# A change to a kernel

A Trainium2 kernel in raw Bass. Each change is traced through the code before it is run; then its result is given, and at the end why.

## The inputs

From the reference program:

~~~python
kernel_name = 'mk_vit_tower_d2_tok_img1024_r4_a0db8c'
~~~

The reference program's inputs, by name, type and shape:

~~~text
x: float32 [16, 3, 96, 96]
L0_tok_W_lin: float32 [256, 768]
L0_tok_b_lin: float32 [256]
L0_tok_class_token: float32 [1, 1, 256]
L0_tok_position_embeddings: float32 [1, 37, 256]
L0_attn_norm1_w: float32 [256]
L0_attn_norm2_w: float32 [256]
L0_attn_g_wq: float32 [256, 256]
L0_attn_g_kv_down: float32 [256, 64]
L0_attn_g_k_up: float32 [64, 64]
L0_attn_g_v_up: float32 [64, 64]
L0_attn_g_wo: float32 [256, 256]
L0_attn_l_wq: float32 [256, 256]
L0_attn_l_wk: float32 [256, 64]
L0_attn_l_wv: float32 [256, 64]
L0_attn_l_wo: float32 [256, 256]
L0_ffn_gate_w: float32 [32, 256]
L0_ffn_gate_bias: float32 [32]
L0_ffn_expert_gate: float32 [32, 128, 256]
L0_ffn_expert_up: float32 [32, 128, 256]
L0_ffn_expert_down: float32 [32, 256, 128]
L0_ffn_shared_gate: float32 [256, 256]
L0_ffn_shared_up: float32 [256, 256]
L0_ffn_shared_down: float32 [256, 256]
L1_attn_qkv_w: float32 [768, 256]
L1_attn_qkv_b: float32 [768]
L1_attn_out_w: float32 [256, 256]
L1_attn_out_b: float32 [256]
L1_ffn_w1: float32 [1024, 256]
L1_ffn_b1: float32 [1024]
L1_ffn_w2: float32 [256, 1024]
L1_ffn_b2: float32 [256]
~~~

## The kernel

This version passes the check below. Parts that the changes do not touch are left out, as marked.

~~~python
from contextlib import ExitStack
import concourse.bass as bass
from concourse import mybir
B = 16
PATCH, GRID = 16, 6
S = GRID * GRID + 1
T = B * S
D = 256
P = 128
C = D // P
KT = 3 * PATCH * PATCH // P
HEADS, KVH, HD = 16, 4, 16
LAT = 64
HALF = T // 2
HB = B // 2
PAIRS = B // 2
EP = 64
ROWS = 64 + S
TP = 640
HALFPOS = HEADS // 2
G4 = HEADS // KVH
VP = 2 * HD
EC = HEADS * S
EXPERTS, TOPK, GROUPS, PER_GROUP = 32, 8, 4, 8
SHARED = 2
UNITS = EXPERTS + SHARED
INNER = 128
EW = 3 * D
TT = 5
FF = 1024
FC = FF // P
DVE_CHUNKS, ACT_CHUNKS, POOL_CHUNKS = (4, 5), 4, (6, 7)
ROUTED_SCALING = 2.5
LN_EPS, RMS_EPS = 1e-5, 1e-6
START_BUSY = 16
BUSY = ((7, (0, 4, 14)), (0, (5, 0, 10)), (3, (5, 4, 8)), (7, (6, 4, 14)), (3, (5, 4, 10)))
LEAD = 3
QK_UNITS = ((0, 0), (1, 0), (2, 0), (2, 1), (0, 1), (1, 1))
ACT_VARIANTS = 4
QP, MIN_RANGE = 127.0, 1e-6
ROUND = 1.5 * 2.0 ** 23
CONST_COLS, VEC_COLS = {}, {}
def _columns(table, widths):
    at = 0
    for name, width in widths:
        table[name] = (at, at + width)
        at += width
    return at
NCONST = _columns(CONST_COLS, [
    ("ident", P), ("mean", P), ("headmean", P), ("swap", P), ("ones", P), ("pairs", P), ("pair_ones", VP), ("minus_ident", S),
    ("cos_g", S), ("sin_g", S), ("cos_l", S), ("sin_l", S), ("onehot8", 8),
    ("tie", 16)])
NVEC = _columns(VEC_COLS, [
    ("pos", C * S), ("base", C * S), ("norm1", C), ("norm2", C), ("qkv_b", 6), ("out_b", C),
    ("b1", FC), ("b2", C), ("gate_bias", EXPERTS)])
NBF = P + S + UNITS
def program(nc, x, w_lin, consts, consts_bf, vecs, g_wq, g_down, g_k, g_v, g_wo, l_wq, l_wk, l_wv, l_wo,
            gate_w, experts, qkv_w, out_w, w1, w2, out):
    f32, f32r, bf16 = mybir.dt.float32, mybir.dt.float32r, mybir.dt.bfloat16
    ALU, ACT, AX = mybir.AluOpType, mybir.ActivationFunctionType, mybir.AxisListType
    with ExitStack() as ctx:
        def sb(name, shape, dt=f32):
            return ctx.enter_context(nc.sbuf_tensor(name, shape, dt))
        def sem(name):
            return ctx.enter_context(nc.semaphore(name))
        region = sb("region", [P, KT * (T + D)])
        patches = region[:, 0:KT * T].rearrange("p (k t) -> p k t", k=KT)
        w_lin_sb = region[:, KT * T:KT * (T + D)].rearrange("p (k d) -> p k d", k=KT)
        hid = region[:, 0:FC * T].rearrange("p (c t) -> p c t", c=FC)
        cst = sb("cst", [P, NCONST])
        cstb = sb("cstb", [P, NBF], bf16)
# ... lines 72 to 74 left out
        gk_sb = sb("gk_sb", [LAT, P])
        gv_sb = sb("gv_sb", [LAT, KVH * HD])
        lk_sb = sb("lk_sb", [P, C, P])
        lv_sb = sb("lv_sb", [P, C, KVH * HD])
        V4 = PAIRS * KVH * VP
        OT = G4 * PAIRS * S
        wo_sb = region[:, OT + V4:OT + V4 + 2 * G4 * D].rearrange("p (b g d) -> p b g d", b=2, g=G4)
        gate_sb = sb("gate_sb", [P, C, EXPERTS])
        qkv_sb = sb("qkv_sb", [P, C, 3 * D])
        outw_sb = sb("outw_sb", [P, C, D])
        w1_sb = sb("w1_sb", [P, C * FF])
        w2_sb = sb("w2_sb", [P, FC * D])
        w1q = sb("w1q", [P, C, FF], bf16)
        w2q = sb("w2q", [P, FC, D], bf16)
        posb = sb("posb", [P, C, S])
        h = sb("h", [P, C, T])
# ... lines 91 to 101 left out
        PAIRCOLS = C * 8 * 2 * S
# ... lines 103 to 107 left out
        V16 = PAIRS * HEADS * 2 * (HD + 1)
        v16 = region[:, 0:V16].rearrange("p (q h b d) -> p q h b d", q=PAIRS, h=HEADS, b=2)
# ... lines 110 to 117 left out
        on = sb("on", [P, 2, 2, P])
# ... lines 119 to 140 left out
        NRING = 4
# ... lines 142 to 144 left out
        wh = [split_all[:, i * EW:(i + 1) * EW] for i in range(NRING)]
        wl = [split_all[:, (NRING + i) * EW:(NRING + i + 1) * EW] for i in range(NRING)]
        pairs_r = split_all[:, 0:P]
        sg, gu, act = ra, rb, rt
        ah = sb("ah", [P, 2, HALF], f32r)
        al = sb("al", [P, 2, HALF], f32r)
# ... lines 151 to 156 left out
        inv = sb("inv", [P, 4])
# ... lines 158 to 163 left out
        psum = ctx.enter_context(nc.psum_tensor("psum", [P, 8, 512], f32))
        ps = [psum[:, i, :] for i in range(8)]
        def const(name, rows=P):
            a, b = CONST_COLS[name]
            return cst[0:rows, a:b]
        def vector(name):
            a, b = VEC_COLS[name]
            return vec[:, a:b]
# ... lines 172 to 174 left out
        def half(hf):
            return slice(hf * HALF, (hf + 1) * HALF)
        def image(b):
            return slice(b * S, (b + 1) * S)
# ... lines 179 to 186 left out
        s_vz = sem("zeros_and_ones_beside_the_values_ready")
# ... lines 188 to 220 left out
        s_wo = sem("attention_projected")
# ... lines 222 to 228 left out
        s_wsh = sem("expert_high_parts_ready")
        s_wsl = sem("expert_low_parts_ready")
# ... lines 231 to 234 left out
        s_ah = sem("activation_high_part_ready")
# ... lines 236 to 253 left out
        s_sc = sem("scales_ready")
        s_wqt = sem("ffn_weight_scaled")
        s_wq = sem("ffn_weights_quantised")
# ... lines 257 to 272 left out
        NPROJ = 3 * 2
        def cent_count(n, hf):
            return 2 * {0: 0, 2: 1, 3: 2, 4: 3}[n] + hf + 1
        def score_bank(a, p):
            return 4 + 2 * (p % 2) if a < 2 else 6
        def variants(engine, dst, src, p, c):
            shape = [P, 8, 2 * S]
            return engine.tensor_tensor(dst[:, p % 2, c, :, :],
                                        src[:, c, 2 * p * S:2 * (p + 1) * S].unsqueeze(1).broadcast_to(shape),
                                        const("onehot8").unsqueeze(2).broadcast_to(shape), ALU.mult)
        @block.sync
        def _(sp):
# ... lines 285 to 289 left out
            sp.dma_start(lv_sb[:], l_wv).then_inc(s_attn_w[1], 16)
            sp.dma_start(w1_sb[:], w1).then_inc(s_ffw, 16)
            sp.dma_start(w2_sb[:], w2).then_inc(s_ffw, 16)
            sp.wait_ge(s_tok, 2)
            sp.dma_start(wo_sb, g_wo).then_inc(s_wo_w, 16)
            sp.dma_start(gate_sb[:], gate_w).then_inc(s_moe_w, 16)
            sp.dma_start(qkv_sb[:], qkv_w).then_inc(s_moe_w, 16)
            sp.dma_start(outw_sb[:], out_w).then_inc(s_moe_w, 16)
            sp.wait_ge(s_wo, 2)
            sp.dma_start(wo_sb, l_wo).then_inc(s_wo_w, 16)
            sp.wait_ge(s_s, 2 * PAIRS)
            for i in range(NRING):
                sp.dma_start(ring[i], experts[i, :, :]).then_inc(s_ring[i], 16)
            with sp.Fori(1, UNITS // NRING) as r:
                for i in range(NRING):
                    sp.wait_ge(s_wsh, r * NRING + (i + 1 - NRING))
                    sp.wait_ge(s_wsl, r * NRING + (i + 1 - NRING))
                    sp.dma_start(ring[i],
                                 experts[bass.ds(r * NRING + i, 1), :, :].rearrange("a p n -> (a p) n"))\
                        .then_inc(s_ring[i], 16)
            for u in range(UNITS - UNITS % NRING, UNITS):
                i = u % NRING
                sp.wait_ge(s_wsh, u + 1 - NRING)
                sp.wait_ge(s_wsl, u + 1 - NRING)
                sp.dma_start(ring[i], experts[u, :, :]).then_inc(s_ring[i], 16)
            for hf in range(2):
                sp.wait_ge(s_fin, 2 * hf + 1)
                sp.dma_start(out[:, 0, half(hf)], x0[:, 0, half(hf)]).then_inc(s_out, 16)
            sp.wait_ge(s_out, 64)
        @block.gpsimd
        def _(pool):
            nc.gpsimd.memset(eps[:, 0:1], LN_EPS).then_inc(s_init, 1)
            nc.gpsimd.memset(eps[:, 1:2], RMS_EPS * LN_EPS / (1.0 + RMS_EPS)).then_inc(s_init, 1)
            nc.gpsimd.memset(eps[:, 2:3], RMS_EPS).then_inc(s_init, 1)
            nc.gpsimd.memset(xn[:, :, T:TP], 0.0).then_inc(s_init, 1)
            nc.gpsimd.memset(latent[:, T:TP], 0.0).then_inc(s_init, 1)
            nc.gpsimd.memset(qt[:, :, T:TP], 0.0).then_inc(s_init, 1)
            nc.gpsimd.memset(e[:, :, EC:], 1.0).then_inc(s_init, 1)
            def norm_weighted(n, weight):
                src = x0 if n == 1 else xc
                for hf in range(2):
                    if n == 1:
                        pool.wait_ge(s_x0, 2 + hf + 1)
                    else:
                        pool.wait_ge(s_cent, cent_count(n, hf))
                    for c in range(C):
                        ins = nc.gpsimd.tensor_scalar(xn[:, c, half(hf)], src[:, c, half(hf)],
                                                      weight[:, c:c + 1], 0.0, ALU.mult, ALU.add)
                    ins.then_inc(s_xw, 1)
            def rope_sums(a):
                for u in range(NPROJ):
                    n = a * NPROJ + u
                    pool.wait_ge(s_rope, n + 1)
                    if n >= 2:
                        pool.wait_ge(s_qk, n - 1)
                    nc.gpsimd.tensor_tensor(rt[:, u % 2, :], ra[:, u % 2, :], rb[:, u % 2, :], ALU.add)\
                        .then_inc(s_rsum, 1)
                    pool.wait_ge(s_rsum, n + 1)
                    pool.wait_ge(s_qars, n + 1)
                    nc.gpsimd.tensor_tensor(rt[:, u % 2, :], rt[:, u % 2, :], rs[:, u % 2, :], ALU.mult)\
                        .then_inc(s_rscaled, 1)
            pool.wait_ge(s_tok, 2)
            nc.gpsimd.memset(region[:, OT:OT + V4], 0.0).then_inc(s_vz, 1)
            norm_weighted(0, vector("norm1"))
            rope_sums(0)
            norm_weighted(1, vector("norm2"))
            rope_sums(1)
            def low_part(u, i):
                pool.wait_ge(s_wsh, u + 1)
                nc.gpsimd.tensor_tensor(wl[i], ring[i], wh[i].bitcast(f32), ALU.subtract)\
                    .then_inc(s_wsl, 1)
            def activation_low_part(n, j):
                pool.wait_ge(s_ah, n + 1)
                nc.gpsimd.tensor_tensor(al[:, j, :], act[:, j, :], ah[:, j, :].bitcast(f32), ALU.subtract)\
                    .then_inc(s_alp, 1)
            low_part(0, 0)
            low_part(1, 1)
            activation_low_part(0, 0)
            low_part(2, 2)
            activation_low_part(1, 1)
            activation_low_part(2, 0)
            low_part(3, 3)
            activation_low_part(3, 1)
            with pool.Fori(1, UNITS // NRING) as r:
                for i in range(NRING):
                    low_part(r * NRING + i, i)
            for u in range(UNITS - UNITS % NRING, UNITS):
                low_part(u, u % NRING)
            pool.wait_ge(s_sc, 1)
            for k, (w, wq_) in enumerate(((w1_sb, w1q), (w2_sb, w2q))):
                nc.gpsimd.tensor_scalar(w[:], w[:], inv[:, k:k + 1], ROUND, ALU.mult, ALU.add).then_inc(s_wqt, 1)
            for k, (w, wq_) in enumerate(((w1_sb, w1q), (w2_sb, w2q))):
                pool.wait_ge(s_wqt, k + 1)
                nc.gpsimd.tensor_scalar(wq_[:].rearrange("p c n -> p (c n)"), w[:], 1.0, -ROUND, ALU.mult, ALU.add)\
                    .then_inc(s_wq, 1)
            nc.gpsimd.memset(region[:, 0:V16], 0.0).then_inc(s_vz, 1)
            pool.wait_ge(s_vz, 2)
            for b in range(2):
                nc.gpsimd.memset(v16[64 * b:64 * b + S, :, :, b, HD:HD + 1], 1.0).then_inc(s_vz, 1)
            pool.wait_ge(s_vz, 4)
            pool.wait_ge(s_qkev, 4)
            for p in range(PAIRS):
                if p >= 2:
                    pool.wait_ge(s_s, 2 * PAIRS + p - 1)
                for c in range(C):
                    ins = variants(nc.gpsimd, qvar, qt, p, c)
                    if c == C - 1:
                        ins.then_inc(s_qvar, 1)
            pool.wait_ge(s_sc, 5)
            for i, ch in enumerate(POOL_CHUNKS):
                nc.gpsimd.tensor_scalar(hid[:, ch, :], hid[:, ch, :], inv[:, 3:4], ROUND, ALU.mult, ALU.add)\
                    .then_inc(s_hqs, 1)
                pool.wait_ge(s_hqs, i + 1)
                nc.gpsimd.tensor_scalar(hidq[:, ch, :], hid[:, ch, :], 1.0, -ROUND, ALU.mult, ALU.add)\
                    .then_inc(s_hqp, 1)
        @block.scalar
        def _(act_e):
            own = [0]
            def link(ins):
                own[0] += 1
                ins.then_inc(s_act_own, 1)
                act_e.wait_ge(s_act_own, own[0])
            for k in range(LEAD):
                act_e.dma_start(w_lin_sb[:, k, :], w_lin[:, k, :]).then_inc(s_x[k], 16)
            act_e.dma_start(cst[:], consts).then_inc(s_cst, 16)
            act_e.dma_start(vec[:], vecs).then_inc(s_cst, 16)
            act_e.dma_start(nt[:, 0:NBF], consts_bf).then_inc(s_cst, 16)
# ... lines 417 to 424 left out
            def load_table(func):
                k = warmed[0]
                warmed[0] += 1
                nc.scalar.activation(spare[:, k:k + 1], eps[:, 0:1], func)
            def norm(n, mean=True, eps_at=0):
                load_table(ACT.Abs_reciprocal_sqrt)
                for hf in range(2):
                    if mean:
                        act_e.wait_ge(s_cent, cent_count(n, hf))
                        src = xc
                    else:
                        act_e.wait_ge(s_x0, 2 + hf + 1)
                        src = x0
                    nc.scalar.activation(sq[:, :, half(hf)], src[:, :, half(hf)], ACT.Square).then_inc(s_sq, 1)
                for hf in range(2):
                    act_e.wait_ge(s_var, 2 * n + hf + 1)
                    nc.scalar.activation(ars[:, half(hf)], ps[2 + hf][:, 0:HALF], ACT.Abs_reciprocal_sqrt,
                                         bias=eps[:, eps_at:eps_at + 1]).then_inc(s_ars, 1)
            def layer_norm_scale(hf):
                act_e.wait_ge(s_xn, hf + 1)
                nc.scalar.activation(var[:, half(hf)], ps[2 + hf][:, 0:HALF], ACT.Copy)
                nc.scalar.activation(ars0[:, half(hf)], ps[2 + hf][:, 0:HALF], ACT.Abs_reciprocal_sqrt,
                                     bias=eps[:, 0:1]).then_inc(s_ars, 1)
            def latent_copied(hf):
                act_e.wait_ge(s_lat, hf + 1)
                nc.scalar.activation(latent[:, half(hf)], ps[2 + hf][0:LAT, 0:HALF], ACT.Copy).then_inc(s_latv, 1)
            def key_variants(a, hf):
                act_e.wait_ge(s_qk, a * NPROJ + QK_UNITS.index((2, hf)) + 1)
                if a == 1:
                    act_e.wait_ge(s_s, PAIRS)
                for g in range(ACT_VARIANTS):
                    ins = nc.scalar.activation(km[:, g // 4, g % 4, half(hf)], sq[:, 0, half(hf)], ACT.Copy,
                                               scale=const("onehot8")[:, g:g + 1])
                ins.then_inc(s_km, 1)
# ... lines 459 to 482 left out
            def outputs_copied(g):
                act_e.wait_ge(s_ott, 2 * g + 2)
                src = ps[2 + g % 2][:].rearrange("p (i w) -> p i w", i=4)
                for c in range(C):
                    dst = ot[:, c, 4 * g * S:4 * (g + 1) * S].rearrange("p (i s) -> p i s", i=4)
                    ins = nc.scalar.activation(dst, src[:, :, 64 * c:64 * c + S], ACT.Identity,
                                               bias=vector("qkv_b")[:, 4 + c:5 + c])
                ins.then_inc(s_ot, 1)
            def last_key_variants(p):
                if p >= 2:
                    act_e.wait_ge(s_sq_s, p - 1)
                for g in range(8):
                    ins = nc.scalar.activation(kvar[:, p % 2, 1, g, :], kt[:, 1, 2 * p * S:2 * (p + 1) * S], ACT.Copy,
                                               scale=const("onehot8")[:, g:g + 1])
                ins.then_inc(s_kvar1, 1)
            def attention(a):
                for p in range(PAIRS + 2):
                    if a == 2 and p + 2 < PAIRS:
                        last_key_variants(p + 2)
                    if p < PAIRS:
                        n = a * PAIRS + p
                        act_e.wait_ge(s_s, n + 1)
                        if n >= 2:
                            act_e.wait_ge(s_o, n - 1)
                        sb0 = score_bank(a, p)
                        nc.scalar.activation(e[0:ROWS, p % 2, 0:EC].rearrange("p (k n) -> p k n", k=2),
                                             psum[0:ROWS, sb0:sb0 + 2, 0:HALFPOS * S], ACT.Exp,
                                             scale=HD ** -0.5).then_inc(s_e, 1)
                    if a == 2 and p >= 4 and p % 2 == 0:
                        outputs_copied((p - 4) // 2)
                if a == 2:
                    outputs_copied(PAIRS // 2 - 1)
            norm(0, eps_at=1)
            for a in range(2):
# ... lines 517 to 520 left out
                act_e.wait_ge(s_vps, a + 1)
                act_e.wait_ge(s_vz, 1)
                for b in range(2):
                    rows = slice(64 * b, 64 * b + S)
# ... lines 525 to 529 left out
            def high_part(u, i, r, reused=True):
                act_e.wait_ge(s_ring[i], r * 16 + 16)
                if reused:
                    act_e.wait_ge(s_down, 2 * (u - NRING + 1))
                    act_e.wait_ge(s_wsl, u - NRING + 1)
                nc.scalar.activation(wh[i], ring[i], ACT.Copy).then_inc(s_wsh, 1)
            AHEAD = 2
            for i in range(AHEAD):
                high_part(i, i, 0, False)
            norm(2)
            for hf in range(2):
# ... lines 541 to 547 left out
            def expert_unit(n, j):
                act_e.wait_ge(s_g, n + 1)
                nc.scalar.activation(sg[:, j, :], ps[4][:, 0:HALF], ACT.Silu).then_inc(s_sg, 1)
                act_e.wait_ge(s_act, n + 1)
                nc.scalar.activation(ah[:, j, :], act[:, j, :], ACT.Copy).then_inc(s_ah, 1)
            for i in range(NRING):
                expert_unit(2 * i, 0)
                high_part(i + AHEAD, (i + AHEAD) % NRING, (i + AHEAD) // NRING, i + AHEAD >= NRING)
                expert_unit(2 * i + 1, 1)
            with act_e.Fori(1, (UNITS - AHEAD) // NRING) as r:
                for i in range(NRING):
                    u = r * NRING + i
                    expert_unit(2 * u, 0)
                    high_part(u + AHEAD, (i + AHEAD) % NRING, r + (i + AHEAD) // NRING)
                    expert_unit(2 * u + 1, 1)
            for u in range(UNITS - AHEAD, UNITS):
                expert_unit(2 * u, 0)
                expert_unit(2 * u + 1, 1)
            act_e.wait_ge(s_acc, 1)
            for hf in range(2):
                for m in range(C):
                    ins = nc.scalar.activation(h[:, m, half(hf)], ps[2 * m + hf][:, 0:HALF], ACT.Copy)
                ins.then_inc(s_h, 1)
            norm(3)
            load_table(ACT.Exp)
            for hf in range(2):
                for c in range(C):
                    act_e.wait_ge(s_qkps, 4 * hf + c + 1)
                    nc.scalar.activation(qt[:, c, half(hf)], ps[4 + 2 * c + hf][:, 0:HALF], ACT.Identity,
                                         bias=vector("qkv_b")[:, c:c + 1]).then_inc(s_qkev, 1)
            for b in range(4):
                if b == 0:
                    act_e.wait_ge(s_kev, 4)
                    act_e.wait_ge(s_vz, 4)
                if b % 2 == 0:
                    last_key_variants(b // 2)
                act_e.wait_ge(s_vps, 2 + b + 1)
                for j in range(2):
                    rows = slice(64 * j, 64 * j + S)
                    ins = nc.scalar.activation(v16[rows, 2 * b:2 * b + 2, :, j, 0:HD],
                                               ps[4 + b][rows, :].rearrange("p (q h d) -> p q h d", q=2, h=HEADS),
                                               ACT.Copy)
                ins.then_inc(s_v, 1)
            attention(2)
            norm(4)
            load_table(ACT.Gelu)
            act_e.wait_ge(s_sc, 4)
            for ch in range(FC):
                act_e.wait_ge(s_f1, ch + 1)
                bank = 4 + 2 * (ch % 2)
                nc.scalar.activation(hid[:, ch, :].rearrange("p (h t) -> p h t", h=2), psum[:, bank:bank + 2, 0:HALF],
                                     ACT.Gelu, bias=b1s[:, ch:ch + 1], scale=sxw[:, 0:1]).then_inc(s_hid, 1)
            act_e.wait_ge(s_sc, 5)
            for ch in range(ACT_CHUNKS):
                nc.scalar.activation(hid[:, ch, :], hid[:, ch, :], ACT.Copy, bias=ROUND, scale=inv[:, 3:4])\
                    .then_inc(s_hs, 1)
            for hf in range(2):
                act_e.wait_ge(s_fin, 2 * hf + 2)
                act_e.dma_start(out[:, 1, half(hf)], x0[:, 1, half(hf)]).then_inc(s_out, 16)
        @block.vector
        def _(dve):
            own = [0]
            def link(ins):
                own[0] += 1
                ins.then_inc(s_dve, 1)
                dve.wait_ge(s_dve, own[0])
            def bc(ap, dims):
                return ap.broadcast_to(dims)
            def newton(y, v, t, eps_at, factor=1.0):
                link(nc.vector.scalar_tensor_tensor(t, v, eps[:, eps_at:eps_at + 1], y, ALU.add, ALU.mult))
                link(nc.vector.scalar_tensor_tensor(t, t, -0.5 * factor, y, ALU.mult, ALU.mult))
                link(nc.vector.scalar_tensor_tensor(y, t, 1.5 * factor, y, ALU.add, ALU.mult))
            def centre(n):
                for hf in range(2):
                    dve.wait_ge(s_mean, cent_count(n, hf))
                    nc.vector.tensor_tensor(xc[:, :, half(hf)], h[:, :, half(hf)],
                                            bc(ps[hf][:, 0:HALF].unsqueeze(1), [P, C, HALF]), ALU.subtract)\
                        .then_inc(s_cent, 1)
            def norm_apply(n, count, eps_at=0, factor=1.0):
                for hf in range(2):
                    dve.wait_ge(s_ars, count + hf + 1)
                    t, y = nt[:, half(hf)], ars[:, half(hf)]
                    link(nc.vector.scalar_tensor_tensor(t, ps[2 + hf][:, 0:HALF], eps[:, eps_at:eps_at + 1], y,
                                                        ALU.add, ALU.mult))
                    link(nc.vector.scalar_tensor_tensor(t, t, -0.5 * factor, y, ALU.mult, ALU.mult))
                    link(nc.vector.scalar_tensor_tensor(t, t, 1.5 * factor, y, ALU.add, ALU.mult))
                    if n < 2:
                        dve.wait_ge(s_xw, 2 * n + hf + 1)
                    nc.vector.tensor_tensor(xn[:, :, half(hf)], (xn if n < 2 else xc)[:, :, half(hf)],
                                            bc(t.unsqueeze(1), [P, C, HALF]), ALU.mult).then_inc(s_xn, 1)
            def layer_norm_stream(hf):
                dve.wait_ge(s_ars, 2 + hf + 1)
                newton(ars0[:, half(hf)], var[:, half(hf)], nt[:, half(hf)], 0)
                for c in range(C):
                    ins = nc.vector.tensor_tensor(x0[:, c, half(hf)], xc[:, c, half(hf)], ars0[:, half(hf)],
                                                  ALU.mult)
                ins.then_inc(s_x0, 1)
            def reduce_peaks(k, n, bank, count):
                dve.wait_ge(s_pkt, count)
                nc.vector.tensor_reduce(pk1[0:1, k:k + n], ps[bank][0:1, 0:n * P].rearrange("p (n c) -> p n c", n=n),
                                        AX.X, ALU.max).then_inc(s_pk1, 1)
            def scales_of(k, n, bank, count):
                dve.wait_ge(s_pkb, count)
                link(nc.vector.tensor_scalar(scale[:, k:k + n], ps[bank][:, 0:n], MIN_RANGE, 1.0 / QP,
                                             ALU.max, ALU.mult))
                return nc.vector.reciprocal(inv[:, k:k + n], scale[:, k:k + n])
# ... lines 654 to 656 left out
                def images(ap):
                    return ap.rearrange("p (b s) -> p b s", s=S)
# ... lines 659 to 689 left out
            def normalise_grouped(a, p):
                n = a * PAIRS + p
                dve.wait_ge(s_o, n + 1)
                bank = ps[p % 2]
                if n >= 1:
                    dve.wait_ge(s_on, n)
                link(nc.vector.reciprocal(rc[:], bank[:, G4 * S:2 * G4 * S]))
                nc.vector.tensor_tensor(ot4[:, :, p * S:(p + 1) * S],
                                        bank[:, 0:G4 * S].rearrange("p (g s) -> p g s", g=G4),
                                        rc[:].rearrange("p (g s) -> p g s", g=G4), ALU.mult).then_inc(s_on, 1)
            def normalise_outputs(p):
# ... lines 701 to 709 left out
                nc.vector.tensor_tensor(on[:, p % 2, :, :].rearrange("p b (h d) -> p h b d", h=HALFPOS),
                                        o[:, :, :, 0:HD],
                                        bc(den.unsqueeze(3), [P, HALFPOS, 2, HD]), ALU.mult).then_inc(s_on, 1)
            nc.vector.memset(wparts[:], 0.0).then_inc(s_zero, 1)
            dve.wait_ge(s_cst, 48)
# ... lines 715 to 727 left out
            for a in range(2):
# ... lines 729 to 740 left out
                for hf in range(2):
                    dve.wait_ge(s_wo, 2 * a + hf + 1)
                    for m in range(C):
                        dst, src = (z[:, m, half(hf)].rearrange("p (q b s) -> p q b s", b=2, s=S)
# ... lines 745 to 761 left out
            def shared_product(n, j):
                dve.wait_ge(s_sg, n + 1)
                dve.wait_ge(s_u, n + 1)
                nc.vector.tensor_tensor(act[:, j, :], sg[:, j, :], ps[5][:, 0:HALF], ALU.mult).then_inc(s_act, 1)
# ... lines 766 to 787 left out
            shared_product(0, 0)
            scales_of(0, 2, 7, 1).then_inc(s_sc, 1)
            link(nc.vector.tensor_scalar(masked[:], masked[:], 0.0, None, ALU.add))
            for t in range(TT):
# ... lines 792 to 813 left out
            def expert_unit(n, j):
                dve.wait_ge(s_sg, n + 1)
                dve.wait_ge(s_u, n + 1)
                ins = nc.vector.tensor_tensor(gu[:, j, :], sg[:, j, :], ps[5][:, 0:HALF], ALU.mult)
                ins.then_inc(s_mulc, 1)
                dve.wait_ge(s_mulc, n + (1 - 2 * SHARED))
                nc.vector.tensor_tensor(act[:, j, :], gu[:, j, :], ps[6][:, 0:HALF], ALU.mult).then_inc(s_act, 1)
                dve.wait_ge(s_ah, n + 1)
                nc.vector.tensor_tensor(al[:, j, :], act[:, j, :], ah[:, j, :].bitcast(f32), ALU.subtract)\
                    .then_inc(s_al, 1)
# ... lines 824 to 854 left out
            for hf in range(2):
                dve.wait_ge(s_wo, 4 + hf + 1)
                for m in range(C):
                    ins = nc.vector.scalar_tensor_tensor(h[:, m, half(hf)], ps[4 + 2 * m + hf][:, 0:HALF],
# ... lines 859 to 866 left out
            reduce_peaks(2, 1, 7, 2)
            scales_of(2, 1, 7, 2).then_inc(s_sc, 1)
            dve.wait_ge(s_sc, 2)
            link(nc.vector.tensor_scalar(xn[:, :, 0:T], xn[:, :, 0:T], inv[:, 2:3], ROUND, ALU.mult, ALU.add))
            nc.vector.tensor_scalar(xq[:], xn[:, :, 0:T], -ROUND, None, ALU.add).then_inc(s_xq, 1)
            nc.vector.tensor_tensor(sxw[:, 0:1], scale[:, 0:1], scale[:, 2:3], ALU.mult).then_inc(s_sc, 1)
            dve.wait_ge(s_sc, 3)
            nc.vector.tensor_scalar(b1s[:], vector("b1"), sxw[:, 0:1], None, ALU.mult).then_inc(s_sc, 1)
            for ch in range(FC):
                dve.wait_ge(s_hid, ch + 1)
# ... lines 877 to 880 left out
            reduce_peaks(3, 1, 3, 3)
            scales_of(3, 1, 3, 3).then_inc(s_sc, 1)
            nc.vector.tensor_tensor(sxw[:, 1:2], scale[:, 1:2], scale[:, 3:4], ALU.mult).then_inc(s_sc, 1)
            dve.wait_ge(s_sc, 5)
            for ch in DVE_CHUNKS:
                ins = nc.vector.tensor_scalar(hid[:, ch, :], hid[:, ch, :], inv[:, 3:4], ROUND, ALU.mult, ALU.add)
            link(ins)
            for ch in (*DVE_CHUNKS, *range(ACT_CHUNKS)):
                if ch < ACT_CHUNKS:
                    dve.wait_ge(s_hs, ch + 1)
                nc.vector.tensor_scalar(hidq[:, ch, :], hid[:, ch, :], -ROUND, None, ALU.add).then_inc(s_hq, 1)
            dve.wait_ge(s_sc, 6)
            link(nc.vector.tensor_scalar(b2s[:], vector("b2"), sxw[:, 1:2], None, ALU.mult))
            for m in range(C):
# ... lines 895 to 903 left out
        def _(pe):
            def mm(out_, lhsT, rhs, start, stop):
                return nc.tensor.matmul(out_, lhsT, rhs, start=start, stop=stop, skip_group_check=True)
            def keep_busy(bank, count, lhsT=ident_bf, rhs=cstb[:, 0:1].broadcast_to([P, HALF])):
                for _ in range(count):
                    mm(ps[bank][:, 0:HALF], lhsT, rhs, True, True)
            def norm(n, mean=True):
                spare_bank, busy = BUSY[n]
                if n:
                    keep_busy(spare_bank, busy[0])
                if mean:
                    for hf in range(2):
                        pe.wait_ge(s_h, cent_count(n, hf))
                        for c in range(C):
                            ins = mm(ps[hf][:, 0:HALF], const("mean"), h[:, c, half(hf)], c == 0, c == C - 1)
                        ins.then_inc(s_mean, 1)
                    spare_bank = 7
                    keep_busy(spare_bank, busy[1])
                for hf in range(2):
                    pe.wait_ge(s_sq, 2 * n + hf + 1)
                    for c in range(C):
                        ins = mm(ps[2 + hf][:, 0:HALF], const("mean"), sq[:, c, half(hf)], c == 0, c == C - 1)
                    ins.then_inc(s_var, 1)
                keep_busy(spare_bank, busy[2])
            def latent_sums(hf):
                pe.wait_ge(s_xn, hf + 1)
                pe.wait_ge(s_ars, 2 + hf + 1)
                for c in range(C):
                    ins = mm(ps[2 + hf][0:LAT, 0:HALF], down_sb[:, c, :], xn[:, c, half(hf)], c == 0, c == C - 1)
                ins.then_inc(s_lat, 1)
# ... lines 934 to 963 left out
            def row_scores(p):
                pe.wait_ge(s_kvar, p + 1)
                pe.wait_ge(s_kvar1, p + 1)
                if p >= 1:
                    pe.wait_ge(s_mx, p)
                for c in range(C):
                    for b in range(2):
                        at = (2 * p + b) * S
                        ins = mm(ps[4 + c][64 * b:64 * b + 64, 0:HALF].rearrange("p (g s) -> p g s", g=8),
                                 qt[:, c, at:at + 64], kvar[:, p % 2, c, :, b * S:(b + 1) * S], True, True)
                ins.then_inc(s_sq_s, 1)
# ... lines 975 to 1021 left out
            def weighted_values(p):
                pe.wait_ge(s_e, 2 * PAIRS + p + 1)
                if p >= 2:
                    pe.wait_ge(s_on, 2 * PAIRS + p - 1)
                for hd in range(HEADS):
                    rows = slice(64 * (hd % 2), 64 * (hd % 2) + EP)
                    cols = slice(hd // 2 * 2 * (HD + 1), (hd // 2 + 1) * 2 * (HD + 1))
                    ins = mm(ps[p % 2][rows, cols], e[0:ROWS, p % 2, hd * S:hd * S + EP],
                             v16[0:ROWS, p, hd, :, :].rearrange("p b d -> p (b d)"), True, True)
                ins.then_inc(s_o, 1)
            def transposes(p):
                pe.wait_ge(s_on, 2 * PAIRS + p + 1)
                g = p // 2
                if p % 2 == 0 and g >= 2:
                    pe.wait_ge(s_ot, g - 1)
                for b in range(2):
                    at = ((p % 2) * 2 + b) * P
                    ins = nc.tensor.transpose(ps[2 + g % 2][:, at:at + P], on[:, p % 2, b, :], const("ident"))
                ins.then_inc(s_ott, 1)
            def project_grouped(a):
                N = HALF // 2
                for hf in range(2):
                    pe.wait_ge(s_on, a * PAIRS + PAIRS // 2 * (hf + 1))
                    for m in range(C):
                        for b in range(2):
                            for g in range(G4):
                                ins = mm(ps[4 + 2 * m + hf][:, b * N:(b + 1) * N], wo_sb[:, b, g, m * P:(m + 1) * P],
                                         ot4[:, g, hf * N:(hf + 1) * N], g == 0, g == G4 - 1)
                    ins.then_inc(s_wo, 1)
            def project_out():
                for hf in range(2):
                    pe.wait_ge(s_ot, 2 * (hf + 1))
                    for m in range(C):
                        for c in range(C):
                            ins = mm(ps[4 + 2 * m + hf][:, 0:HALF], outw_sb[:, c, m * P:(m + 1) * P],
                                     ot[:, c, half(hf)], c == 0, c == C - 1)
                    ins.then_inc(s_wo, 1)
            def half_ready(a, hf):
                pe.wait_ge(s_qk, a * NPROJ + (NPROJ // 2, NPROJ)[hf])
                pe.wait_ge(s_km, 2 * a + hf + 1)
                pe.wait_ge(s_kmv, 2 * a + hf + 1)
            def attention(a):
                lead = 1 if a == 2 else 0
                for p in range(PAIRS + 2 + lead):
                    if a == 2 and p < PAIRS:
                        row_scores(p)
                    if a == 2 and p == lead:
                        pe.wait_ge(s_v, 6)
                    if a < 2 and p == PAIRS // 2:
                        half_ready(a, 1)
                    if 0 <= p - lead < PAIRS:
                        scores(a, p - lead)
                    if 0 <= p - lead - 1 < PAIRS:
                        if a < 2 and p == 1:
                            pe.wait_ge(s_v, a + 1)
                            pe.wait_ge(s_qk, NPROJ * (a + 1))
                        if a < 2:
                            grouped_values(a, p - 1)
                        else:
                            weighted_values(p - 2)
                    if a == 2 and 0 <= p - lead - 2:
                        transposes(p - 3)
            def peak_rows(k, n, bank, count):
                pe.wait_ge(s_pk, count)
                for q in range(n):
                    ins = mm(ps[bank][0:1, q * P:(q + 1) * P], pk[:, k + q:k + q + 1], const("ident"), True, True)
                ins.then_inc(s_pkt, 1)
            def peak_broadcast(k, n, bank, count):
                pe.wait_ge(s_pk1, count)
                mm(ps[bank][:, 0:n], const("ones", 1), pk1[0:1, k:k + n], True, True).then_inc(s_pkb, 1)
# ... lines 1092 to 1127 left out
            def seed(m):
                for hf in range(2):
                    mm(ps[2 * m + hf][:, 0:HALF], const("ident"), h[:, m, half(hf)], True, False)
            peak_rows(0, 2, 7, 2)
            pe.wait_ge(s_cent, cent_count(2, 1))
# ... lines 1133 to 1141 left out
            ins.then_inc(s_log, 1)
            def three(out_, parts_w, parts_x, start, stop):
                (w_hi, w_lo), (x_hi, x_lo) = parts_w, parts_x
                mm(out_, w_hi, x_hi, start, False)
                mm(out_, w_hi, x_lo, False, False)
                return mm(out_, w_lo, x_hi, False, stop)
            def up_sums(u, i, hf, first=False, shared=False, wait_for_weights=False):
                n = 2 * u + hf
                if hf == 0:
                    pe.wait_ge(s_wsl, u + 1)
                if not first:
                    pe.wait_ge(s_sg, n)
                for c in range(C):
                    cols = slice(c * INNER, (c + 1) * INNER)
                    ins = three(ps[4][:, 0:HALF], (wh[i][:, cols], wl[i][:, cols]),
                                (xh[:, c, half(hf)], xl[:, c, half(hf)]), c == 0, c == C - 1)
                ins.then_inc(s_g, 1)
                if not first:
                    pe.wait_ge(s_act, n)
                for c in range(C):
                    cols = slice(D + c * INNER, D + (c + 1) * INNER)
                    ins = three(ps[5][:, 0:HALF], (wh[i][:, cols], wl[i][:, cols]),
                                (xh[:, c, half(hf)], xl[:, c, half(hf)]), c == 0, c == C - 1)
                if wait_for_weights:
                    pe.wait_ge(s_wrow, 1)
                if not shared:
                    sel = select_bf[0:96, bass.ds(u, 1)].broadcast_to([96, P])
                    ins = mm(ps[6][:, 0:HALF], sel, wrow[0:96, half(hf)], True, True)
                ins.then_inc(s_u, 1)
            def down_sums(u, i, hf, shared=False):
                n = 2 * u + hf
                if shared:
                    pe.wait_ge(s_alp, n + 1)
                else:
                    pe.wait_ge(s_al, n + (1 - 2 * SHARED))
                for m in range(C):
                    cols = slice(2 * D + m * P, 2 * D + (m + 1) * P)
                    ins = three(ps[2 * m + hf][:, 0:HALF], (wh[i][:, cols], wl[i][:, cols]),
                                (ah[:, hf, :], al[:, hf, :]), False, False)
                ins.then_inc(s_down, 1)
            pe.wait_ge(s_xs, 1)
            up_sums(0, 0, 0, first=True, shared=True)
            seed(1)
            peak_broadcast(0, 2, 7, 1)
            pe.wait_ge(s_xs, 2)
            up_sums(0, 0, 1, shared=True)
            down_sums(0, 0, 0, shared=True)
            up_sums(1, 1, 0, shared=True)
            down_sums(0, 0, 1, shared=True)
            up_sums(1, 1, 1, shared=True)
            down_sums(1, 1, 0, shared=True)
            pe.wait_ge(s_wp, 1)
            for t in range(TT):
                ins = nc.tensor.transpose(ps[7][:].bitcast(bf16)[0:96, t * P:(t + 1) * P], wparts[:, t, :],
                                          ident_bf)
            ins.then_inc(s_wt, 1)
            up_sums(2, 2, 0, wait_for_weights=True)
            down_sums(1, 1, 1, shared=True)
            for u in (2, 3):
                up_sums(u, u, 1)
                down_sums(u, u, 0)
                up_sums(u + 1, (u + 1) % NRING, 0)
                down_sums(u, u, 1)
            with pe.Fori(1, (UNITS - 1) // NRING) as r:
                for i in range(NRING):
                    u, nxt = r * NRING + i, (i + 1) % NRING
# ... lines 1208 to 1210 left out
                    down_sums(u, i, 1)
            for u in range((UNITS - 1) // NRING * NRING, UNITS):
                i = u % NRING
                up_sums(u, i, 1)
                down_sums(u, i, 0)
                if u + 1 < UNITS:
                    up_sums(u + 1, (i + 1) % NRING, 0)
                down_sums(u, i, 1)
            pe.wait_ge(s_down, 2 * UNITS)
            mm(ps[7][0:1, 0:1], const("ones")[:, 0:1], const("ones")[:, 0:1], True, True).then_inc(s_acc, 1)
            norm(3)
            for hf in range(2):
                pe.wait_ge(s_xn, 6 + hf + 1)
                for part in range(2):
                    for c in range(C):
                        bank = ps[4 * (1 - part) + 2 * c + hf][:, 0:HALF]
                        for k in range(C):
                            ins = mm(bank, qkv_sb[:, k, part * D + c * P:part * D + (c + 1) * P],
                                     xn[:, k, half(hf)], k == 0, k == C - 1)
                        ins.then_inc(s_qkps, 1)
            for b in range(4):
                pe.wait_ge(s_qkev, (1, 3, 2, 4)[b])
                for q in range(2):
                    for k in range(C):
                        for j in range(2):
                            at = (4 * b + 2 * q + j) * S
                            ins = mm(ps[4 + b][64 * j:64 * j + 64, q * D:(q + 1) * D],
                                     xn[:, k, at:at + 64], qkv_sb[:, k, 2 * D:3 * D], k == 0, k == C - 1)
                ins.then_inc(s_vps, 1)
            pe.wait_ge(s_kev, 4)
            pe.wait_ge(s_kmr, 1)
            pe.wait_ge(s_v, 4)
            pe.wait_ge(s_vz, 4)
            attention(2)
            project_out()
            norm(4)
            keep_busy(7, 8)
            peak_rows(2, 1, 7, 3)
            peak_broadcast(2, 1, 7, 2)
            keep_busy(0, 10)
            pe.wait_ge(s_wq, 2)
            pe.wait_ge(s_xq, 1)
            for ch in range(FC):
                if ch >= 2:
                    pe.wait_ge(s_hid, ch - 1)
                for hf in range(2):
                    for c in range(C):
                        ins = mm(ps[4 + 2 * (ch % 2) + hf][:, 0:HALF], w1q[:, c, ch * P:(ch + 1) * P],
                                 xq[:, c, half(hf)], c == 0, c == C - 1)
                ins.then_inc(s_f1, 1)
            keep_busy(0, 10)
            peak_rows(3, 1, 3, 4)
            peak_broadcast(3, 1, 3, 3)
            keep_busy(0, 10)
            order = (*DVE_CHUNKS, *range(ACT_CHUNKS), *POOL_CHUNKS)
            for n, ch in enumerate(order):
                if ch in POOL_CHUNKS:
                    pe.wait_ge(s_hqp, POOL_CHUNKS.index(ch) + 1)
                else:
                    pe.wait_ge(s_hq, n + 1)
                for hf in range(2):
                    for m in range(C):
                        ins = mm(ps[2 * m + hf][:, 0:HALF], w2q[:, ch, m * P:(m + 1) * P],
                                 hidq[:, ch, half(hf)], n == 0, n == FC - 1)
                    if n == FC - 1:
                        ins.then_inc(s_f2, 1)
def constants():
    import numpy as np
    f = np.float32
    c = np.zeros((P, NCONST), f)
    row = np.arange(P)
    def put(name, a):
        lo, hi = CONST_COLS[name]
        c[:, lo:hi] = a
    put("ident", np.eye(P))
    put("mean", 1.0 / D)
    put("swap", row[:, None] == (row[None, :] ^ 1))
    put("headmean", (row[:, None] // HD == row[None, :] // HD) / HD)
    put("ones", 1.0)
    token = row % 64
    real = token < S
    put("pair_ones", (row[:, None] // 64 == np.arange(VP)[None, :] // HD) & real[:, None])
    put("pairs", (row[:, None] // 64 == row[None, :] // 64) & real[:, None] & real[None, :])
    put("minus_ident", -((token[:, None] == np.arange(S)[None, :]) & real[:, None]).astype(f))
    d = row % HD
    for name, base in (("g", 1000000.0), ("l", 10000.0)):
        inv_freq = f(1.0) / f(base) ** (np.arange(0, HD, 2, dtype=f) / f(HD))
        freqs = np.arange(S, dtype=f)[:, None] * inv_freq[None, :].astype(f)
        put("cos_" + name, np.cos(freqs).astype(f).T[d // 2, :])
        put("sin_" + name, np.sin(freqs).astype(f).T[d // 2, :] * np.where(d % 2 == 0, -1, 1)[:, None])
    put("onehot8", row[:, None] // HD == np.arange(8)[None, :])
    g = np.arange(GROUPS)
    put("tie", (g[None, :] < g[:, None]).astype(f).reshape(1, 16))
    b = np.zeros((P, NBF), f)
    b[:, 0:P] = np.eye(P)
    b[:, P:P + S] = np.where(real[:, None] & (token[:, None] > np.arange(S)[None, :]), -32768.0, 0.0)
    for u in range(SHARED, UNITS):
        for part in range(3):
            b[part * EXPERTS + u - SHARED, P + S + u] = 1.0
# ... lines 1310 to 1312 left out
    def chunks(w):
        k, n = w.shape
        return np.ascontiguousarray(w.reshape(k // P, P, n).transpose(1, 0, 2))
# ... lines 1316 to 1320 left out
    def put(name, rows):
        lo, hi = VEC_COLS[name]
        v[:, lo:hi] = rows.reshape(P, hi - lo)
# ... lines 1324 to 1339 left out
    def by_group(w):
        rows = w.reshape(KVH, C, 2, HD, D).transpose(0, 3, 2, 1, 4).reshape(KVH, HD, G4, D)
        padded = np.zeros((KVH, 2, HD, 2, G4, D), w.dtype)
        for b in range(2):
            padded[:, b, :, b] = rows
        return padded.reshape(P, 2, G4, D)
# ... lines 1346 to 1366 left out
_ORDER = ["x", "w_lin", "consts", "consts_bf", "vecs", "g_wq", "g_down", "g_k", "g_v", "g_wo", "l_wq", "l_wk",
          "l_wv", "l_wo", "gate_w", "experts", "qkv_w", "out_w", "w1", "w2"]
def kernel(**inputs):
# ... lines 1370 to 1375 left out
    args = [nc.dram_tensor(f"in_{k}", arrays[k].shape, mybir.dt.from_np(arrays[k].dtype), kind="ExternalInput").ap()
            for k in _ORDER]
    out = nc.dram_tensor("out", (P, C, T), mybir.dt.float32, kind="ExternalOutput").ap()
# ... lines 1379 to 1383 left out
~~~

## The check

Each version is built for the chip and then run in the instruction-level simulator with its race detector on. The run must end, and the outputs must be finite and agree with the reference within bounds. A version can fail by a data race, a semaphore race, a deadlock, NaN or inf, wrong values, a read of memory that it has not written, or a refusal by the build. The simulator fills memory that was never written with NaN and refuses most reads of bytes that still belong to an earlier tile. The race detector takes semaphore waits and drains, with what follows from them, as order. Queue order serves between TensorE's matmuls and transposes, except in the row-tile case below; on another engine it does not order a compute instruction's write after an earlier compute instruction's read, whatever the distance. It also counts as data races, when nothing orders them, two engines on one PSUM bank and 32-partition quadrant, reads included; two matmuls from different row tiles of one tiling mode into one bank and quadrant; and two Pool instructions in which different Q7 cores both read or both write the same 16 partitions, the cores being counted from each operand's start partition. A wait on an engine's compute instruction covers its earlier compute instructions. Most reads of SBUF or PSUM bytes last written under another tensor's name are refused, padding included.

## Change 1, to the kernel above

~~~diff
--- before.py
+++ after.py
@@ -37,6 +37,9 @@
 LEAD = 3
 QK_UNITS = ((0, 0), (1, 0), (2, 0), (2, 1), (0, 1), (1, 1))
 ACT_VARIANTS = 4
+WPIECES, VPIECES = 8, 8
+WPIECE, VPIECE = C * FF // WPIECES, PAIRS * HEADS * 2 * (HD + 1) // VPIECES
+VZ = 1 + VPIECES + 2
 QP, MIN_RANGE = 127.0, 1e-6
 ROUND = 1.5 * 2.0 ** 23
 CONST_COLS, VEC_COLS = {}, {}
@@ -370,23 +373,33 @@
             activation_low_part(2, 0)
             low_part(3, 3)
             activation_low_part(3, 1)
-            with pool.Fori(1, UNITS // NRING) as r:
-                for i in range(NRING):
-                    low_part(r * NRING + i, i)
-            for u in range(UNITS - UNITS % NRING, UNITS):
+            def quantise_piece(k):
+                w, wq_ = ((w1_sb, w1q), (w2_sb, w2q))[k // WPIECES]
+                cols = slice(k % WPIECES * WPIECE, (k % WPIECES + 1) * WPIECE)
+                nc.gpsimd.tensor_scalar(w[:, cols], w[:, cols], inv[:, k // WPIECES:k // WPIECES + 1], ROUND,
+                                        ALU.mult, ALU.add).then_inc(s_wqt, 1)
+                pool.wait_ge(s_wqt, k + 1)
+                nc.gpsimd.tensor_scalar(wq_[:].rearrange("p c n -> p (c n)")[:, cols], w[:, cols], 1.0, -ROUND,
+                                        ALU.mult, ALU.add).then_inc(s_wq, 1)
+            def clear_piece(k):
+                cols = slice(k * VPIECE, (k + 1) * VPIECE)
+                nc.gpsimd.memset(region[:, cols], 0.0).then_inc(s_vz, 1)
+            for u in range(NRING, UNITS):
                 low_part(u, u % NRING)
-            pool.wait_ge(s_sc, 1)
-            for k, (w, wq_) in enumerate(((w1_sb, w1q), (w2_sb, w2q))):
-                nc.gpsimd.tensor_scalar(w[:], w[:], inv[:, k:k + 1], ROUND, ALU.mult, ALU.add).then_inc(s_wqt, 1)
-            for k, (w, wq_) in enumerate(((w1_sb, w1q), (w2_sb, w2q))):
-                pool.wait_ge(s_wqt, k + 1)
-                nc.gpsimd.tensor_scalar(wq_[:].rearrange("p c n -> p (c n)"), w[:], 1.0, -ROUND, ALU.mult, ALU.add)\
-                    .then_inc(s_wq, 1)
-            nc.gpsimd.memset(region[:, 0:V16], 0.0).then_inc(s_vz, 1)
-            pool.wait_ge(s_vz, 2)
-            for b in range(2):
-                nc.gpsimd.memset(v16[64 * b:64 * b + S, :, :, b, HD:HD + 1], 1.0).then_inc(s_vz, 1)
-            pool.wait_ge(s_vz, 4)
+                k = u - NRING
+                if k == 0:
+                    pool.wait_ge(s_sc, 1)
+                    pool.wait_ge(s_wo, 4)
+                if k < 2 * WPIECES:
+                    quantise_piece(k)
+                elif k < 2 * WPIECES + VPIECES:
+                    clear_piece(k - 2 * WPIECES)
+                elif k == 2 * WPIECES + VPIECES:
+                    pool.wait_ge(s_vz, 1 + VPIECES)
+                    pool.wait_ge(s_wsl, u + 1)
+                    for b in range(2):
+                        nc.gpsimd.memset(v16[64 * b:64 * b + S, :, :, b, HD:HD + 1], 1.0).then_inc(s_vz, 1)
+                    pool.wait_ge(s_vz, VZ)
             pool.wait_ge(s_qkev, 4)
             for p in range(PAIRS):
                 if p >= 2:
@@ -578,7 +591,7 @@
             for b in range(4):
                 if b == 0:
                     act_e.wait_ge(s_kev, 4)
-                    act_e.wait_ge(s_vz, 4)
+                    act_e.wait_ge(s_vz, VZ)
                 if b % 2 == 0:
                     last_key_variants(b // 2)
                 act_e.wait_ge(s_vps, 2 + b + 1)
@@ -1170,14 +1183,18 @@
                 ins.then_inc(s_u, 1)
             def down_sums(u, i, hf, shared=False):
                 n = 2 * u + hf
+                pe.wait_ge(s_ah, n + 1)
+                for m in range(C):
+                    cols = slice(2 * D + m * P, 2 * D + (m + 1) * P)
+                    for w in (wh, wl):
+                        mm(ps[2 * m + hf][:, 0:HALF], w[i][:, cols], ah[:, hf, :], False, False)
                 if shared:
                     pe.wait_ge(s_alp, n + 1)
                 else:
                     pe.wait_ge(s_al, n + (1 - 2 * SHARED))
                 for m in range(C):
                     cols = slice(2 * D + m * P, 2 * D + (m + 1) * P)
-                    ins = three(ps[2 * m + hf][:, 0:HALF], (wh[i][:, cols], wl[i][:, cols]),
-                                (ah[:, hf, :], al[:, hf, :]), False, False)
+                    ins = mm(ps[2 * m + hf][:, 0:HALF], wh[i][:, cols], al[:, hf, :], False, False)
                 ins.then_inc(s_down, 1)
             pe.wait_ge(s_xs, 1)
             up_sums(0, 0, 0, first=True, shared=True)
@@ -1240,7 +1257,7 @@
             pe.wait_ge(s_kev, 4)
             pe.wait_ge(s_kmr, 1)
             pe.wait_ge(s_v, 4)
-            pe.wait_ge(s_vz, 4)
+            pe.wait_ge(s_vz, VZ)
             attention(2)
             project_out()
             norm(4)
@@ -1248,7 +1265,7 @@
             peak_rows(2, 1, 7, 3)
             peak_broadcast(2, 1, 7, 2)
             keep_busy(0, 10)
-            pe.wait_ge(s_wq, 2)
+            pe.wait_ge(s_wq, 2 * WPIECES)
             pe.wait_ge(s_xq, 1)
             for ch in range(FC):
                 if ch >= 2:
~~~

### Trace

1. The diff, hunk by hunk.
- Constants: adds `WPIECES`, `VPIECES`, `WPIECE`, `VPIECE`, `VZ`.
- Pool: the `Fori` over low parts becomes a Python loop over u = 4..33. Quantising (`w1_sb`, `w2_sb`, `w1q`, `w2q`, `inv`; `s_wqt`, `s_wq`) and clearing of `region`/`v16` (`s_vz`) move inside it, behind `s_sc` 1 and `s_wo` 4.
- ACT: the `s_vz` wait goes from 4 to `VZ`.
- PE `down_sums`: a new wait on `s_ah`. The products with `ah` are issued first, and `wh*al` follows the low-part wait. Banks are 2m+hf.
- PE: the `s_vz` wait becomes `VZ`, and the `s_wq` wait goes from 2 to 16.

2. Constants. C=2, FF=1024, so `WPIECE` = 2048/8 = 256. `w2_sb` has FC*D = 8*256 = 2048 columns, so the same 256 fits it. V16 = 8*16*2*17 = 4352, so `VPIECE` = 544 and eight pieces end at 4352 exactly. `VZ` = 1+8+2 = 11. All names used are defined above the insertion.

3. Does the loop reach every branch? UNITS = 34, so k = 0..29. k = 0..7 quantises `w1`, 8..15 quantises `w2`, 16..23 clears, and k = 24 (u = 28) writes the ones. k = 25..29 only make low parts. The old loop covered u = 4..31 and then 32, 33, so the same units are made with the same slots u % 4. `s_wsl` still ends at 34.

4. Semaphore totals. `s_wqt` rises one per piece, and the wait k+1 directly follows increment k+1: 1 at k=0, 9 at k=8, 16 at k=15. `s_wq` ends at 16, which PE awaits. `s_vz` is 1 from the early memset, 9 after the clears and 11 after the ones. All three `VZ` waits need exactly the final 11. All these increments come from Pool, so no other engine's increment can meet the waits. ACT's earlier `s_vz` wait of 1 stays satisfied.

5. Are the weights free to be rewritten during the expert phase? The old code awaited `s_sc` 1 as well, though later. That increment sits on the reciprocal of `scales_of(0, 2, 7, 1)`, behind `s_pkb`, behind PE's `peak_broadcast`, behind `s_pk1` and the peak rows with `pe.wait_ge(s_pk, count)`, count 2. Peaks cannot be formed before `w1_sb` and `w2_sb` are read, so both scales and the weight reads precede. The peak code itself is left out. The second tensor_scalar of a piece reads what the first wrote, after the wait on `s_wqt`. The next piece has other columns. Later DVE writes to `inv` touch columns 2 and 3 only.

6. Is `region` free at k = 16? OT = 4*8*37 = 1184, V4 = 8*4*32 = 1024, and `wo_sb` spans 2208..4256. The clear spans 0..4352, thus `ot4`, the grouped values and `wo_sb`. Their reader is PE, and `project_grouped` increments `s_wo` once per half: 2 after a=0, 4 after a=1. The wait `s_wo` 4 stands at k = 0 and covers PE's earlier instructions, `grouped_values` included. DVE's `ot4` writes are ordered through `s_on` and ACT's value writes through `s_v`, which PE awaited. The l_wo load must precede the projection; its PE wait is left out. `project_out` raises `s_wo` to 6 only later, so 4 means what it should.

7. Could another tenant of `region` live through the expert phase? The printed views are `patches`, `w_lin_sb`, `hid`, `wo_sb` and `v16`. `hid` is written after attention 2. The ring is loaded after `s_s` 16, while `ot4` and `wo_sb` are still in use, so overlap with them would already corrupt. The definitions of `xh`, `xl`, `z` and `ring` are left out; no printed line puts them in `region`.

8. Pool core rule. The memset for b = 1 starts at partition 64, so its cores are counted from there and differ from those of full-height instructions writing 64..100. Before it stand clears, quantising and `low_part(28)`. `pool.wait_ge(s_vz, 9)` covers the clears and what precedes them, and `pool.wait_ge(s_wsl, 29)` covers `low_part(28)`, whose increment is the 29th. The b = 0 memset writes 0..36, disjoint from 64..100. `low_part(29)` follows the wait for 11. The Trainium skill's GPSIMD Engine Reference says that consecutive Pool instructions are no barrier between cores; each crossing here has a wait.

9. Does ACT write `v16` after the ones? `act_e.wait_ge(s_vz, VZ)` at b = 0 precedes all value copies, and they touch d 0..15 against the ones' d 16. PE reads after `s_v` and `s_vz` 11. Rows outside the images are cleared to zero as before.

10. Ring hazards with slower Pool units. `low_part(u)` waits `s_wsh` u+1, and ACT's `high_part` waited `s_down` 2(u-3) and `s_wsl` u-3. For u = 4 that is 2 and 1: PE finished unit 0. The SP refill waits `s_wsh` and `s_wsl`, each at u-3. The added Pool work only delays these.

11. Is there a cycle? At u = 4 Pool awaits `s_sc` 1 and `s_wo` 4. The first needs PE's `up_sums(0, 0, 0)`, which needs `s_wsl` 1, and the second precedes the expert phase. Low parts 0..4 are already issued. `s_sc` 1 also follows `shared_product(0, 0)`, which needs only `s_sg` 1 and `s_u` 1. Nothing loops back to unit 5.

12. `down_sums`. For n = 0, ACT's `ah` copy raises `s_ah` to 1, and PE reads `ah[:, 0]` then. Is `ah` overwritten for n = 2 while read? That copy awaits `s_act` 3, hence `s_u` 3 from `up_sums(1, 1, 0)`, issued after `down_sums(0, 0, 0)`; MATMULs complete in program order per the Trainium skill's TensorE page. At unit r*4+i the same alternation holds, and so at n = 67. `wl[i]` was awaited by `up_sums` through `s_wsl` u+1. `ah` n always comes before `al` n, so the earlier wait adds no cycle.

13. Arithmetic and PSUM. Per bank the products are wh*ah, wl*ah, wh*al, the same three terms, all start False onto the seed. Only rounding order changes. `seed(1)` precedes the first down sums; the `seed(0)` call is left out but sat before the same writes. `s_down` stays on the last matmul. Operand dtypes are those of before.

14. Weighing. Counts, coverage and core crossings close on printed lines, and PSUM accumulation does but for the left-out `seed(0)` call. The riskiest new access is the Pool clearing of `region[:, 0:4352]` during the expert phase, closed by `pool.wait_ge(s_wo, 4)`. The remaining doubt is an unprinted tenant of `region`. The forecast is a pass.

Verdict before the run: it passes the check (chance of passing: 84 in 100).

### Result

The version passed the check. It also gave the right result on a Trainium2 chip.

## Why change 1 passed

A near version failed with a data race:

~~~text
RaceCondition: Serialization hazard (Pool instruction with Q7 core 4 writing SBUF partitions 64-79 then Pool instruction with Q7 core 0 writing SBUF partitions 64-79): the earlier instruction is Pool instruction #118 and engine Pool is only synchronized with Pool instructions through #117 when the current instruction issues; two Q7 cores both reading, or both writing, the same 16 SBUF partitions at the same time can corrupt data and hang the Pool engine (seen on trn2 hardware). Make the Pool engine wait for the earlier instruction's completion before it issues the current one.
Earlier instruction:
[cut]
~~~

From that version to this one:

~~~diff
--- before.py
+++ after.py
@@ -397,6 +397,8 @@
                 elif k == 2 * WPIECES + VPIECES:
                     pool.wait_ge(s_vz, 1 + VPIECES)
+                    pool.wait_ge(s_wsl, u + 1)
                     for b in range(2):
                         nc.gpsimd.memset(v16[64 * b:64 * b + S, :, :, b, HD:HD + 1], 1.0).then_inc(s_vz, 1)
+                    pool.wait_ge(s_vz, VZ)
             pool.wait_ge(s_qkev, 4)
             for p in range(PAIRS):
~~~

The easiest place to break is the pair of ones memsets into `v16` at k = 24 (u = 28), now set among the low parts. The one for b = 1 starts at partition 64, and the Q7 cores are counted from the operand's start, so core 0 serves partitions 64-79. A full-height Pool instruction serves those partitions with core 4. Just before the memsets stands `low_part(28, 0)`, which writes `wl[0]` over all 128 partitions.

`pool.wait_ge(s_vz, 1 + VPIECES)` covers the clears and everything issued before them, but not this low part. `pool.wait_ge(s_wsl, u + 1)` covers it: 29 is exactly its increment.

The near version lacked that wait. Its message names core 4 writing 64-79, then core 0 writing 64-79, with Pool synchronised only through #117 and the earlier instruction being #118. The message does not name the operands; the pair is likely `low_part(28)` and the memset for b = 1.

The near version also lacked `pool.wait_ge(s_vz, VZ)`, which keeps `low_part(29)` behind the same memset. That second pair was not run alone. The rule comes from the message and the check's text; the code shows which pair meets it.

The trace in hindsight. The forecast was right. Step 8 decided it: it found the start-64 memset, the low part before it and both waits, with 29 recounted correctly. Step 6 also closes: `s_wo` reaches 4 after a=1, and `wo_sb` ends at 2208 + 2048 = 4256, inside the 4352 cleared.

Step 5 rested partly on the left-out peak code, step 6 on a left-out wait for the l_wo load, step 7 on left-out definitions of `xh`, `xl`, `z` and `ring`, and step 13 on the left-out `seed(0)` call. The pass settles these doubts for the simulator, and the chip run gave the right result, though one right run does not prove that no race exists.

To carry over. When Pool work is moved between other Pool instructions, check each operand that starts at a partition other than 0 against its new neighbours on both sides, and match each crossing with a Pool wait whose count includes that neighbour's own increment or a later Pool compute instruction's, or with an explicit drain.
